# A change to a kernel

A Trainium2 kernel in raw Bass. Each change is traced through the code before it is run; then its result is given, and at the end why.

## The inputs

From the reference program:

~~~python
kernel_name = 'mk_adj_resnorm_d4_adj_64_10cda7'
~~~

The reference program's inputs, by name, type and shape:

~~~text
x: float32 [4096, 64]
adj: float32 [4096, 4096]
L0_gnn_weight: float32 [4, 64, 64]
L1_gnn_W_gat: float32 [64, 64]
L1_gnn_a_gat: float32 [128, 1]
L1_gnn_w_ih_e: float32 [192, 128]
L1_gnn_w_hh_e: float32 [192, 64]
L1_gnn_b_ih_e: float32 [192]
L1_gnn_b_hh_e: float32 [192]
L1_gnn_w_ih_n: float32 [192, 64]
L1_gnn_w_hh_n: float32 [192, 64]
L1_gnn_b_ih_n: float32 [192]
L1_gnn_b_hh_n: float32 [192]
L2_gnn_weight: float32 [64, 64]
L2_gnn_bias: float32 [64]
L3_gnn_weight: float32 [64, 64]
L3_gnn_bias: float32 [64]
~~~

## The kernel

This version passes the check below. Parts that the changes do not touch are left out, as marked.

~~~python
from contextlib import ExitStack
import numpy as np
import concourse.bass as bass
from concourse import mybir
ALU = mybir.AluOpType
ACT = mybir.ActivationFunctionType
# ... lines 7 to 12 stand in the diff
N = 4096
F = 64
NB = N // P
QC = 1024
NQ = N // QC
GB = 4
NS = NB // GB
# ... lines 20 to 25 stand in the diff
LEAK = 0.2
NEG_INF = 9.0e15
# ... lines 28 to 38 left out
def adjacency_stack(nc, adjT, x, xT, cheb_w, gatWT, gat_a2, wieT, wheT, bie, bhe, winT, whnT, bin_, bhn,
# ... lines 40 to 42 left out
    ctx = ExitStack()
    with ctx:
        def sb(name, shape, dt=F32):
            return ctx.enter_context(nc.sbuf_tensor(name, shape, dt))
        def sem(name):
# ... lines 48 to 53 stand in the diff
        room_f = sb("room_f", [P, CB, F])
        stage_words = sb("stage_words", [P, 2 * GB * P])
        turn_in = sb("turn_in", [P, QC])
        node_words = sb("node_words", [P, 3 * NB])
        diag = node_words[:, 0:NB]
        degrees = node_words[:, NB:3 * NB].rearrange("p (b n) -> p b n", n=2)
# ... lines 60 to 65 stand in the diff
        offdiag_b = sb("offdiag_b", [P, P], BF16)
        ones = sb("ones", [P, 32], BF16)
# ... lines 68 to 83 left out
        w_score = sb("w_score", [P, 2])
        gat_a_sb = sb("gat_a_sb", [F, 2])
        w2_sb = sb("w2_sb", [P, 2 * F])
        w2_before = sb("w2_before", [P, 2 * F])
# ... lines 88 to 94 left out
        def carve(words, reset=None):
            if reset is not None:
                at[0] = reset
            a = at[0]
            at[0] += words
            assert at[0] <= WORK, at[0]
            return work[:, a:a + words]
# ... lines 102 to 117 left out
        codes = codes_words.bitcast(U8).rearrange("p (t k c) -> p t k c", t=2, k=GB)
        totals = stage_words[:]
# ... lines 120 to 130 stand in the diff
        edge_T = carve(2 * P)
        carve(2 * P)
        assert at[0] == 13 * QC
        hid = carve(CB * 8 * F).rearrange("p (c g n) -> p c g n", c=CB, g=2)
# ... lines 135 to 141 stand in the diff
        assert at[0] <= WORK - 2 * QC
# ... lines 143 to 154 stand in the diff
        aggT = carve(N // 2)
        angles = carve(3 * QC).rearrange("p (u c) -> p u c", u=3)
        fold_odd = carve(8 * HALF).rearrange("p (i c) -> p i c", c=HALF)
# ... lines 158 to 211 left out
        for I, order in ORDERS:
# ... lines 213 to 270 left out
        PAIRS = 2 * NS
        L2_TILES = [(Q, s) for part in ((1, 2, 3, 0), (4, 5), (6, 7)) for Q in (0, 1) for s in part]
# ... lines 273 to 278 stand in the diff
        GROUPS = ((0, 1), (2,), (3,))
        ROOT_AT, SCALE_AT = (21, 29), (22, 30)
# ... lines 281 to 287 stand in the diff
                eng.wait_ge(decay_used, i - DECAYS + 1)
        def dve_decays(i):
            return max(i - ACT_ONLY, 0)
        block = ctx.enter_context(nc.Block())
        loaded = [sem(f"loaded{r}") for r in range(RING)]
# ... lines 293 to 322 left out
        normed = [sem(f"normed{l}") for l in range(3)]
        out_stored = sem("out_stored")
# ... lines 325 to 332 stand in the diff
        rect_ready = sem("rect_ready")
        pair_used = sem("pair_used")
        sums_copied = [sem(f"sums_copied_{e}") for e in ("dve", "act")]
        hT_ready = sem("hT_ready")
        hT_copied = sem("hT_copied")
        scores_ready = sem("scores_ready")
        scores_read = sem("scores_read")
        shares_made = sem("shares_made")
        shares_spread = sem("shares_spread")
        sums_weighted = sem("sums_weighted")
        hid_ready = sem("hid_ready")
        hid_read = sem("hid_read")
# ... lines 345 to 354 left out
        h2T_copied = sem("h2T_copied")
        support_ready = sem("support_ready")
        support_read = sem("support_read")
# ... lines 358 to 444 left out
        for a in tiles:
# ... lines 446 to 459 left out
            last_use[a.slot] = a.t
            a.room = ring[:, a.slot] if a.slot < RING else spare[:, a.slot - RING]
# ... lines 462 to 469 stand in the diff
        def later_after(chain, j):
            return NB * chain + j + 1
        def codes_after(n):
            return (NS + 1) * (n // NS) + n % NS + 2
# ... lines 474 to 476 left out
        def _(sp):
            def wait_for_last_use(t):
                a = tiles[t]
                sp.wait_ge(tile_multiplied, t + 1)
                sp.wait_ge(row_added, rows_after(a))
                if a.p == 0:
                    sp.wait_ge(mask_made, 2 * (a.n + 1))
                if a.counts:
                    sp.wait_ge(tile_signed, a.n + 1)
                if a.chain:
                    sp.wait_ge(later_made, later_after(a.order, min(GB * (a.s + 1), NB - 1)))
            for a in tiles:
# ... lines 489 to 492 left out
                sp.dma_start(a.room, adj_slots[:, a.g:a.g + 1, :, a.q:a.q + 1, :].rearrange(
                    "p a k b c -> p (a k) (b c)")).then_inc(tile_in[a.slot], 16)
                if a.t == 2:
                    for i in range(2):
# ... lines 497 to 507 stand in the diff
                sp.wait_ge(decay_act, n)
# ... lines 509 to 515 stand in the diff
                    wait_for_codes_read(i - RING + 1)
                for t in range(2):
                    sp.wait_ge(codes_stored[t], (NS * NQ // 2 + Q * NS + s + 1) * 16)
                src = codes_dram[Q * NS + s:Q * NS + s + 1].rearrange("a h p n -> p (a h) n")
                sp.dma_start(code_in[:, r].rearrange("p h k c -> p h (k c)"), src).then_inc(code_loaded[r], 16)
            def load_edges(u):
                if u.off:
                    b = u.rows[0]
                    sp.dma_start(u.edges, adj_slots[:, b // GB, b % GB, u.I, :]).then_inc(edges_in[u.row], 16)
                    return
                for h, b in enumerate(u.rows):
                    src = u.columns(adj_slots[:, b // GB, b % GB, u.I, :], h)
                    sp.dma_start(u.edges[:, h * HALF:(h + 1) * HALF].rearrange("p (t c) -> p t c", t=2), src).then_inc(
                        edges_in[u.row], 16)
            def load_strip(quad):
                u = units[quad_ends[quad]]
                for t in range(2):
                    first = t * HALF + u.part % 2 * 2 * P
                    if u.off:
                        src = adj_slots[:, u.I * 2:(u.I + 1) * 2, :, u.J:u.J + 1, first:first + 2 * P].rearrange(
                            "p g k b c -> p (g k) (b c)")
                        sp.dma_start(strip_part(quad, t), src).then_inc(strip_in[quad % 2], 16)
                        continue
                    for g in range(2):
# ... lines 540 to 546 stand in the diff
                load_edges(u)
            sp.wait_ge(decay_used, SLOTS - 2)
            for u in units[2:4]:
                load_edges(u)
            wait_for_codes_read(SLOTS)
# ... lines 552 to 555 left out
            for done, kind, i in sorted(turns):
                if kind == 0:
                    sp.wait_ge(gathered, done)
                    load_edges(units[i])
                if kind == 1:
                    sp.wait_ge(mirror_weighted, quad_turns[i - 2])
# ... lines 562 to 623 left out
        def _(pe):
            def first(n):
# ... lines 626 to 630 left out
                for c in range(8):
                    b = n * 8 + c
                    part = xT_parts[n // 2][:, b % (NB // 2) * P:(b % (NB // 2) + 1) * P]
# ... lines 634 to 642 left out
            def add_base(a):
                u, bank = a.t % 2, 2 + 4 * (a.q % 2)
# ... lines 645 to 686 left out
            for a in tiles:
# ... lines 688 to 697 left out
                for pair in range(2):
                    for h in range(2):
                        start, stop = a.s == 0 and pair == 0, a.s == NS - 1 and pair == 1
                        cols = slice(h * HALF, (h + 1) * HALF)
# ... lines 702 to 723 left out
            pe.sem_inc(pair_used, 2)
            pe.wait_ge(turn_read, turns0)
            pe.wait_ge(rows_read, 1)
            def turn_h(n):
                pe.wait_ge(normed[0], n + 1)
                if n:
                    pe.wait_ge(hid_read, n * CB)
                for c in range(CB):
                    mm = nc.tensor.transpose(ps[0:F, 6 + c // 4, (c % 4) * P:(c % 4 + 1) * P], X[:, n * CB + c, :],
                                             ident[:])
# ... lines 734 to 744 stand in the diff
                pe.wait_ge(hT_copied, n + 1)
                pe.wait_ge(shares_made, n + 1)
                for c in range(CB):
                    mm = nc.tensor.matmul(ps[:, 6 + c // 4, (c % 4) * P:(c % 4 + 1) * P],
                                          shares[:, c].rearrange("p n f -> p (n f)"), ident[:], start=True, stop=True)
                mm.then_inc(shares_spread, 1)
            def hidden(n, blocks):
# ... lines 752 to 760 stand in the diff
                                     skip_group_check=True)
                    nc.tensor.matmul(ps[:, bank, 4 * F:7 * F], weighted_in[:, cols], w_att[:], start=False, stop=True,
                                     skip_group_check=True).then_inc(hid_ready, 1)
            def turn_rows(n):
# ... lines 765 to 782 stand in the diff
                pe.wait_ge(support_read, NQ)
                pe.wait_ge(edge_turned, NQ + 4)
                nc.tensor.matmul(ps[:, 4, 0:F], edge_T[:, 0:P], w2_before[:, F:2 * F], start=True, stop=True)
                nc.tensor.matmul(ps[:, 4, F:2 * F], edge_T[0:F, P:2 * P], w2_sb[0:F, 0:F], start=True,
                                 stop=True).then_inc(support_ready, 1)
# ... lines 788 to 794 stand in the diff
                        score(q - 1)
                    if q and m == 7:
# ... lines 797 to 810 stand in the diff
                        start = m == 0 and i == 0
                        stop = m == PAIRS - 1 and i == 1
                        rows = X[:, g * GB + k, :]
# ... lines 814 to 830 stand in the diff
                split_first = Q < 2
                blocks = range(1 if split_first and s == 0 else 0, GB)
                opens, closes = s == (1 if split_first else 0), s == NS - 1
                if s == 0 and not split_first or closes and split_first:
                    pe.wait_ge(part_made[1][2], NQ + 1)
                else:
                    pe.wait_ge(part_made[1][2], s // 2 + 1)
                pe.wait_ge(decay_act, i + 1)
                pe.wait_ge(decay_pool, i + 1)
                if dve_decays(i + 1):
# ... lines 841 to 847 stand in the diff
                    pe.wait_ge(bias_raised, 1)
# ... lines 849 to 884 left out
            def turn_sides(g):
# ... lines 886 to 892 left out
                for n in GROUPS[g]:
                    for c in range(GB):
                        for h in range(2):
                            row, bank = (32 * n, 2 + h) if g == 0 else (32 * h, 7)
# ... lines 897 to 973 left out
            def gather(u):
# ... lines 975 to 980 left out
                for h, b in enumerate(u.rows):
# ... lines 982 to 986 left out
                    for t in range(2):
                        cols = slice(u.targets[h] * 2 * P, (u.targets[h] + 1) * 2 * P)
# ... lines 989 to 1019 left out
            def turn_sums(n):
                for j in range(GB):
                    for h in range(2):
                        cols = slice(n * HALF + j * P, n * HALF + (j + 1) * P)
# ... lines 1024 to 1056 left out
        def copy_product(act, n):
            last = tiles[n * NS]
            act.wait_ge(tile_multiplied, (n + 1) * NS)
            if n:
# ... lines 1061 to 1078 stand in the diff
        @block.scalar
        def _(act):
            def put(dst, src):
                act.dma_start(dst, src).then_inc(consts_in, 16)
            act.dma_start(X[:], x).then_inc(x_in, 16)
# ... lines 1084 to 1101 left out
            def read_base(q):
                bank = 2 + 4 * (q % 2)
# ... lines 1104 to 1133 left out
            def copy_counts(n, q):
                row = 32 * q
                act.wait_ge(counts_made, (n + 1) * NS)
                if n:
                    act.wait_ge(counts_turned, n)
                nc.scalar.activation(count_in, ps[:, 6:8, :].rearrange("p h c -> p (h c)"), ACT.Copy).then_inc(
                    counts_copied, 1)
                act.wait_ge(counts_copied, 2 * n + 1)
                nc.scalar.activation(count_in[0:1, :], totals[row:row + 1, :], ACT.Copy).then_inc(counts_copied, 1)
# ... lines 1143 to 1158 left out
            def copy_sums(n):
                act.wait_ge(pair_used, (n + 1) * PAIRS + 2)
# ... lines 1161 to 1167 stand in the diff
                    act.wait_ge(hid_ready, n * CB)
                nc.scalar.activation(hT[0:F, :], ps[0:F, 6:8, :].rearrange("p h c -> p (h c)"), ACT.Copy).then_inc(
                    hT_copied, 1)
# ... lines 1171 to 1174 left out
            def read_hidden(n, blocks):
                if n:
# ... lines 1177 to 1183 stand in the diff
            def new_state(n):
                act.wait_ge(new_raw, n + 1)
# ... lines 1186 to 1190 left out
            def copy_rows(n):
                act.wait_ge(h2T_ready, n + 1)
                if n:
                    act.wait_ge(support_ready, n)
# ... lines 1195 to 1201 stand in the diff
                    nc.scalar.activation(edge_T[0:F, 1:P], h2T[0:F, 1:P], ACT.Copy).then_inc(edge_turned, 1)
                    nc.scalar.activation(edge_T[0:F, P:2 * P], h2T[0:F, 0:1].broadcast_to([F, P]), ACT.Copy).then_inc(
                        edge_turned, 1)
            def wrap_edge():
                act.wait_ge(support_ready, NQ)
                act.wait_ge(h2T_copied, NQ)
                nc.scalar.activation(edge_T[F:P, 0:1], h2T[F:P, 4 * P - 1:4 * P], ACT.Copy).then_inc(edge_turned, 1)
                nc.scalar.activation(edge_T[F:P, 1:P], h2T[F:P, 3 * P:4 * P - 1], ACT.Copy).then_inc(edge_turned, 1)
            def read_supports(n):
                act.wait_ge(support_ready, n + 1)
# ... lines 1212 to 1218 stand in the diff
                if m:
                    act.wait_ge(rest_made[1][m - 1], n + 1)
                else:
                    act.wait_ge(support_read, n + 1)
                rows = support[:] if n < NQ else support[:, 0:1, :]
                nc.scalar.activation(parts2[:, blocks, m * F:(m + 1) * F], rows, ACT.Copy).then_inc(
                    part_made[1][m], 1)
            def make_decays(i):
                blocks = 3 if i < ACT_ONLY else 2
                act.wait_ge(code_loaded[i % RING], (i // RING + 1) * 16)
                wait_for_room(act, i)
                Q, s = L2_TILES[i]
                first = 1 if s == 0 and Q < 2 else 0
                if first:
                    act.wait_ge(codes_made, codes1_after(NQ * PAIRS - 1))
                    nc.scalar.activation(first_decay[:, Q, :].rearrange("p (h c) -> p h c", h=2), code_in[:, i % RING, :, 0, :],
                                         ACT.Relu, bias=bits_bias[:], scale=CODE_STEP)
                nc.scalar.activation(decay[i % DECAYS][:, first:blocks, :].rearrange("p k (h c) -> p k h c", h=2),
                                     code_in[:, i % RING, :, first:blocks, :].rearrange("p h k c -> p k h c"), ACT.Relu,
                                     bias=bits_bias[:], scale=CODE_STEP).then_inc(decay_act, 1)
            def make_codes1(q, m):
                n, u = q * PAIRS + m, m % 2
                act.wait_ge(later_made, later_after(NQ + q, 2 * m + 1))
                act.wait_ge(codes_stored[u], (NS * NQ // 2 + n // 2) * 16)
# ... lines 1243 to 1246 left out
                two = later1[:, 2 * u:2 * u + 2, :].rearrange("p j c -> p (j c)")
# ... lines 1248 to 1250 left out
                act.dma_start(codes_dram[q * NS + m // 2, 1][:, u * QC:(u + 1) * QC], codes1[:, u]).then_inc(
                    codes_stored[u], 16)
# ... lines 1253 to 1263 stand in the diff
                        copy_sums(q - 1)
                    if q and m == 1:
                        copy_h(q - 1)
                    if q and m == 4:
                        exps(q - 1)
                    if q >= 2 and m == 7:
# ... lines 1270 to 1281 stand in the diff
                    if q and m == 15:
# ... lines 1283 to 1290 stand in the diff
                    act.wait_ge(sum2_turned, Q)
                else:
                    act.wait_ge(hid_ready, NB)
                nc.scalar.activation(sums2_in[Q][:, HALF:QC], ps[:, 2 * Q + 1, :], ACT.Copy).then_inc(sum2_copied, 1)
# ... lines 1295 to 1302 left out
            def copy_nodes(n):
                act.wait_ge(uv_ready, n + 1)
                cols = slice(n * QC, (n + 1) * QC)
                banks = ps[:, 2 * n:2 * n + 2, :].rearrange("p h c -> p (h c)")
# ... lines 1307 to 1309 left out
            def copy_first_signs():
                act.wait_ge(sides_turned, 1)
                act.wait_ge(sign_rows_set, 3)
                for n in GROUPS[0]:
                    row = ps[32 * n:32 * n + 1, 2:4, :].rearrange("p h c -> p (h c)")
                    nc.scalar.activation(signs_w[n][0:1, :], row, ACT.Copy, scale=-2.0 * FAR).then_inc(signs_copied, 1)
                    nc.scalar.activation(signs_m[n][0:1, :], row, ACT.Copy).then_inc(signs_copied, 1)
            def copy_signs(n):
                act.wait_ge(sides_turned, n)
                for h in range(2):
                    row, cols = ps[32 * h:32 * h + 1, 7, :], slice(h * HALF, (h + 1) * HALF)
# ... lines 1321 to 1369 left out
            def copy_last_nodes(h):
                act.wait_ge(uv_ready, 4 + h)
                cols = slice(3 * QC + h * HALF, 3 * QC + (h + 1) * HALF)
# ... lines 1373 to 1425 left out
            def size_roots(i):
                two = slice(2 * i * CB, 2 * (i + 1) * CB)
# ... lines 1428 to 1431 left out
            def size_decay(i):
                two = slice(2 * i * CB, 2 * (i + 1) * CB)
# ... lines 1434 to 1472 left out
        def _(dve):
# ... lines 1474 to 1481 left out
            def norm_sums(n, squares):
# ... lines 1483 to 1488 left out
                rows = Y[:, blocks, :]
# ... lines 1490 to 1639 left out
            read_turned(turns0 - 1)
            norm()
# ... lines 1642 to 1658 stand in the diff
                count = [first]
# ... lines 1660 to 1671 left out
            def copy_sums(n):
                dve.wait_ge(pair_used, (n + 1) * PAIRS + 2)
# ... lines 1674 to 1680 stand in the diff
            reset, update, new_in, new_hid = (hid[:, :, :, i * F:(i + 1) * F] for i in range(4))
            def cut_own_edges(n):
# ... lines 1683 to 1689 left out
                V.tensor_tensor(degrees[:, blocks, :], degrees[:, blocks, :], own_link, ALU.subtract).then_inc(
                    degree_steps, 1)
            def score_gate(n):
                step = gate_step(n, 0)
# ... lines 1694 to 1700 stand in the diff
                step(V.scalar_tensor_tensor(e, scores, LEAK, scores, ALU.mult, ALU.max))
# ... lines 1702 to 1731 left out
            def update_gate(n):
                step = gate_step(n, 19)
                dve.wait_ge(new_made, n + 1)
                hidden = X[:, n * CB:(n + 1) * CB, :].unsqueeze(2).broadcast_to([P, CB, 2, F])
# ... lines 1736 to 1741 left out
            def end_gate(n):
# ... lines 1743 to 1746 left out
                V.tensor_tensor(Y[:, blocks, :], gate[:, :, 0, :], X[:, blocks, :], ALU.add).then_inc(layer1_sum, 1)
            def centre_rows(l, n):
# ... lines 1749 to 1751 left out
                step(V.tensor_reduce(stats[:, 0, blocks], Y[:, blocks, :], AX_X, ALU.add))
                step(V.tensor_scalar(stats[:, 1, blocks], stats[:, 0, blocks], 1.0 / F, None, ALU.mult))
                step(V.tensor_tensor(Y[:, blocks, :], Y[:, blocks, :],
                                     stats[:, 1, blocks].unsqueeze(2).broadcast_to(wide), ALU.subtract))
# ... lines 1756 to 1761 stand in the diff
                    var_made[l], 1)
            def scale_rows1(n):
# ... lines 1764 to 1767 left out
                V.tensor_tensor(Y[:, blocks, :], Y[:, blocks, :],
                                stats[:, 5, blocks].unsqueeze(2).broadcast_to(wide), ALU.mult).then_inc(normed[1], 1)
            def rest2(n, m):
                blocks = slice(n * CB, (n + 1) * CB) if n < NQ else slice(0, 1)
                rows = support[:] if n < NQ else support[:, 0:1, :]
                dve.wait_ge(part_made[1][m], n + 1)
                if m:
                    dve.wait_ge(rest_made[1][0], n + 1)
                V.tensor_tensor(rows, rows, parts2[:, blocks, m * F:(m + 1) * F], ALU.subtract).then_inc(
                    rest_made[1][m], 1)
            def raise_bias():
                dve.wait_ge(support_read, NQ + 1)
                V.scalar_tensor_tensor(b2_sb[:], ps[:, 4, F:2 * F], 2.0, b2_sb[:], ALU.mult, ALU.add).then_inc(
                    bias_raised, 1)
            def open_chain(q):
                if q:
                    dve.wait_ge(codes_made, codes1_after(q * PAIRS - 2))
# ... lines 1785 to 1793 left out
                                       ALU.add).then_inc(later_made, 1)
# ... lines 1795 to 1801 stand in the diff
                        open_chain(q)
                    if s // 2 == q:
                        mine = own_blocks(ring[:, r], s % 2, pair)
                        V.tensor_tensor(own, mine, ident[:].unsqueeze(1).broadcast_to([P, 2, P]),
# ... lines 1806 to 1810 left out
                        dve.wait_ge(later_made, later_after(NQ + q, min(2 * m + 2, NB - 1)))
                        V.tensor_tensor(mine, mine, offdiag[:].unsqueeze(1).broadcast_to([P, 2, P]),
                                        ALU.mult).then_inc(diag_cut, 1)
                        dve.wait_ge(pair_used, q * PAIRS + m + 1)
# ... lines 1815 to 1817 left out
                    else:
                        extend_chain(q, 2 * m, edges[:, 0, HALF:QC])
                        dve.wait_ge(pair_used, q * PAIRS + m + 1)
# ... lines 1821 to 1823 left out
                    dve.wait_ge(later_made, later_after(NQ + q, min(2 * m + 2, NB - 1)))
                    dve.wait_ge(negs_made, q * PAIRS + m + 1)
# ... lines 1826 to 1856 left out
            def make_decays(i):
                dve.wait_ge(code_loaded[i % RING], (i // RING + 1) * 16)
                wait_for_room(dve, i)
                V.tensor_scalar(decay[i % DECAYS][:, 2, :].rearrange("p (h c) -> p h c", h=2),
                                code_in[:, i % RING, :, 2, :], CODE_STEP, CODE_STEP, ALU.mult, ALU.add).then_inc(decay_dve, 1)
# ... lines 1862 to 1900 left out
            def scale2_rows(g):
                narrow = [P, CB, F - 1]
                for n in GROUPS[g]:
                    rows = slice(n * CB, (n + 1) * CB)
                    V.tensor_tensor(U[:, rows, 0:F - 1], Y[:, rows, 1:F], stats[:, 9, rows].unsqueeze(2).broadcast_to(narrow),
                                    ALU.mult).then_inc(ext_steps, 1)
                for n in GROUPS[g]:
                    rows = slice(n * CB, (n + 1) * CB)
# ... lines 1909 to 2044 left out
            def sum_move(n):
# ... lines 2046 to 2048 left out
                if n % 2:
                    two = slice((n - 1) * CB, (n + 1) * CB)
                    V.tensor_scalar(stats[:, 1, two], stats[:, 1, two], TINY_SIZE, None, ALU.max).then_inc(
                        size_raised, 1)
            def move_size(i):
                two = slice(2 * i * CB, 2 * (i + 1) * CB)
# ... lines 2055 to 2061 left out
            def move_scale(i):
                two = slice(2 * i * CB, 2 * (i + 1) * CB)
# ... lines 2064 to 2186 left out
def kernel(**inputs):
# ... lines 2188 to 2196 left out
    rows = np.empty((N, F), np.float32)
    rows[node_order()] = result.results[0]["out_nodes"].transpose(1, 0, 2).reshape(N, F)
    return rows
~~~

## The check

Each version is built for the chip and then run in the instruction-level simulator with its race detector on. The run must end, and the outputs must be finite and agree with the reference within bounds. A version can fail by a data race, a semaphore race, a deadlock, NaN or inf, wrong values, a read of memory that it has not written, or a refusal by the build. The simulator fills memory that was never written with NaN and refuses most reads of bytes that still belong to an earlier tile.

## Change 1, to the kernel above

~~~diff
--- before.py
+++ after.py
@@ -7,6 +7,7 @@
 AX_X = mybir.AxisListType.X
 F32 = mybir.dt.float32
 BF16 = mybir.dt.bfloat16
+F32R = mybir.dt.float32r
 I16 = mybir.dt.int16
 U8 = mybir.dt.uint8
 P = 128
@@ -20,6 +21,7 @@
 HALF = 512
 CB = QC // P
 RING = 4
+RING1 = 3
 SLOTS = NQ * NS
 RING0 = 6
 EPS = 1e-5
@@ -48,6 +50,9 @@
             return ctx.enter_context(nc.semaphore(name))
         ps = ctx.enter_context(nc.psum_tensor("ps", [P, 8, HALF], F32))
         WORK = 26 * 1024
+        with ExitStack() as under:
+            under.enter_context(nc.sbuf_tensor("ring_low", [P, RING1, GB, QC], F32))
+            less = under.enter_context(nc.sbuf_tensor("less", [P, 2, 2, QC], F32R))
         ring = sb("ring", [P, RING, GB, QC])
         X = sb("X", [P, NB, F])
         Y = sb("Y", [P, NB, F])
@@ -60,6 +65,9 @@
         sides = node_words[:, 0:NB]
         edge_sum = sb("edge_sum", [P, NB])
         stats = sb("stats", [P, 10, NB])
+        with ExitStack() as under:
+            more = under.enter_context(nc.sbuf_tensor("more", [P, 2, 2, QC], F32R))
+            parts = under.enter_context(nc.sbuf_tensor("parts", [P, NB, 2 * F], F32R))
         work = sb("work", [P, WORK])
         ident = sb("ident", [P, P])
         offdiag = sb("offdiag", [P, P])
@@ -120,11 +128,8 @@
         base = base_words.bitcast(BF16).rearrange("p (h q c) -> p h q c", h=2, q=NQ)
         spare = work[:, WORK - 2 * GB * QC:WORK].rearrange("p (r k c) -> p r k c", r=2, k=GB)
         assert at[0] <= WORK - 2 * GB * QC
-        more_words = carve(2 * 2 * QC // 2, 0)
-        less_words = carve(2 * 2 * QC // 2)
-        more, less = (w.bitcast(BF16).rearrange("p (t k c) -> p t k c", t=2, k=2) for w in (more_words, less_words))
-        parts = carve(NB * 3 * F // 2).bitcast(BF16).rearrange("p (b n) -> p b n", n=3 * F)
-        gate_words = carve(CB * 2 * F)
+        decay_words = [carve(2 * QC, 0), carve(2 * QC)]
+        carve(NB * 2 * F)
         parts2 = carve(NB * 3 * F // 2).bitcast(BF16).rearrange("p (b n) -> p b n", n=3 * F)
         weighted_in = carve(QC)
         h2T = carve(HALF)
@@ -135,7 +140,8 @@
         negs_words = carve(2 * 2 * QC)
         negs = negs_words.rearrange("p (t k c) -> p t k c", t=2, k=2)
         hT = carve(QC)[0:F + 1, :]
-        shares = carve(CB * P).rearrange("p (c n f) -> p c n f", c=CB, n=2)
+        gate_words = carve(CB * 2 * F)
+        shares = gate_words.rearrange("p (c n f) -> p c n f", c=CB, n=2)
         small = carve(16 * 2 * CB).rearrange("p (i c n) -> p i c n", i=16, c=CB)
         own = carve(2 * P).rearrange("p (k c) -> p k c", k=2)
         codes1 = carve(2 * 2 * HALF // 4).bitcast(U8).rearrange("p (t n) -> p t n", t=2)
@@ -143,12 +149,12 @@
         later1 = stage_words[:].bitcast(BF16).rearrange("p (j c) -> p j c", c=HALF)
         gate = gate_words.rearrange("p (c g f) -> p c g f", c=CB, g=2)
         code_in = ring[:, 0].rearrange("p k c -> p (k c)").bitcast(U8).rearrange("p (r h k c) -> p r h k c", r=4, h=2, k=GB)
-        decay_rooms = [work[:, WORK - 2 * QC:WORK], ring[:, 1, 0:2, :].rearrange("p k c -> p (k c)"), more_words, less_words]
+        decay_rooms = [work[:, WORK - 2 * QC:WORK], ring[:, 1, 0:2, :].rearrange("p k c -> p (k c)"), *decay_words]
         decay = [w.bitcast(I16).rearrange("p (k c) -> p k c", k=GB) for w in decay_rooms]
         DECAYS = len(decay)
         first_decay = stage_words[:].bitcast(I16).rearrange("p (q c) -> p q c", q=2)
         support = room_f
-        square_rooms = [None, gate_words[:, 0:CB * F].rearrange("p (c f) -> p c f", f=F), room_f[:]]
+        square_rooms = [None, room_f[:], room_f[:]]
         SIGN_ROWS = slice(96, 98)
         U_COLS = 2 * F
         fold_hi = carve(4 * HALF, 0).rearrange("p (i c) -> p i c", c=HALF)
@@ -273,6 +279,16 @@
         L2_TILES += [(Q, s) for Q in (2, 3) for s in range(NS)]
         def ends_at(Q):
             return L2_TILES.index((Q, NS - 1))
+        def tail_quarter(n):
+            return n == NQ - 1
+        def score_bank(n):
+            return 5 if tail_quarter(n) else 6
+        def hid_banks(n):
+            return 3 if tail_quarter(n) else 2
+        def hid_bank(n, c):
+            return 8 - hid_banks(n) + c % hid_banks(n)
+        def row_bank(n):
+            return 4 if n >= 2 else 7
         SUM_AT, READ_AT, SPREAD_AT = (15, 17, 25), (17, 19, 27), (18, 20, 28)
         TURN_AT, OUT_AT = (22, 23, 30), (24, 25)
         FOLD_BANKS = (0, 2, 4, 7)
@@ -281,7 +297,7 @@
         ACT_ONLY = 12
         def wait_for_room(eng, i):
             if i == 1:
-                eng.wait_ge(pair_used, 2 + 2 * (SLOTS - RING + 2))
+                eng.wait_ge(pair_used, used1(SLOTS - 2))
             if i in (2, 3):
                 eng.wait_ge(pair_used, 2 + 2 * SLOTS)
             if i >= DECAYS:
@@ -325,8 +341,8 @@
         rows_turned = sem("rows_turned")
         rows_read = sem("rows_read")
         gat_ready = sem("gat_ready")
-        part_made = [[sem(f"part{m}_made{l}") for m in range(3)] for l in (1, 2)]
-        rest_made = [[sem(f"rest{m}_made{l}") for m in range(2)] for l in (1, 2)]
+        part_made = [[sem(f"part{m}_made{l}") for m in range(3 if l == 2 else 1)] for l in (1, 2)]
+        rest_made = [[sem(f"rest{m}_made{l}") for m in range(2 if l == 2 else 1)] for l in (1, 2)]
         diag_cut = sem("diag_cut")
         diag_steps = sem("diag_steps")
         negs_made = sem("negs_made")
@@ -462,8 +478,12 @@
         slot_after = last_use[0:RING]
         def waits_for_tile(eng, a):
             eng.wait_ge(tile_in[a.slot], a.arrived)
+        def slot1(q, s):
+            return (q * NS + s + 1) % RING1
         def loads(q, s):
-            return (q * 2 + s // RING + 1) * 16
+            return ((q * NS + s) // RING1 + 1) * 16
+        def used1(T):
+            return 2 + 2 * (T + 1)
         ROWS_SEEN = (1, 2, 2)
         def rows_after(a):
             return SLOTS * sum(ROWS_SEEN[0:a.p]) + ROWS_SEEN[a.p] * (a.t % SLOTS + 1)
@@ -497,11 +517,11 @@
                         sp.dma_start(xT_parts[i], xT[:, i * (N // 2):(i + 1) * (N // 2)]).then_inc(xT_in[i], 16)
             for q in range(NQ):
                 for s in range(NS):
-                    r, g = s % RING, s
-                    if q == 0 and s < RING:
-                        wait_for_last_use(slot_after[s])
+                    r, g = slot1(q, s), s
+                    if q == 0 and s < RING1:
+                        wait_for_last_use(slot_after[r])
                     else:
-                        sp.wait_ge(pair_used, q * PAIRS + (2 + 2 * (s - RING + 1)))
+                        sp.wait_ge(pair_used, used1(q * NS + s - RING1))
                     sp.dma_start(ring[:, r], adj_slots[:, g:g + 1, :, q:q + 1, :].rearrange(
                         "p a k b c -> p (a k) (b c)")).then_inc(loaded[r], 16)
             def wait_for_codes_read(n):
@@ -509,7 +529,7 @@
                 sp.wait_ge(decay_pool, n)
                 if dve_decays(n):
                     sp.wait_ge(decay_dve, dve_decays(n))
-            sp.wait_ge(pair_used, 2 + 2 * (SLOTS - RING + 1))
+            sp.wait_ge(pair_used, used1(SLOTS - 3))
             for i, (Q, s) in enumerate(L2_TILES):
                 r = i % RING
                 if i >= RING:
@@ -540,7 +560,7 @@
                         src = adj_slots[:, u.I * 2 + g, 2:GB, u.J, first:first + 2 * P]
                         sp.dma_start(strip_part(quad, t)[:, 2 * g:2 * g + 2, :], src).then_inc(strip_in[quad % 2], 16)
             for r in (2, 3):
-                sp.wait_ge(pair_used, 2 + 2 * (SLOTS - RING + r + 1))
+                sp.wait_ge(pair_used, used1(SLOTS - 1))
                 load_strip(r - 2)
             wait_for_codes_read(SLOTS - 2)
             for u in units[0:2]:
@@ -734,11 +754,12 @@
                 mm.then_inc(hT_ready, 1)
             def score(n):
                 for copied in sums_copied:
-                    pe.wait_ge(copied, 2 * (n + 1))
+                    pe.wait_ge(copied, 3 * (n + 1))
+                pe.wait_ge(hT_copied, n + 1)
                 if n:
                     pe.wait_ge(hid_read, n * CB)
                 for c in range(CB):
-                    mm = nc.tensor.matmul(ps[:, 5, 2 * c:2 * c + 2], turn_in[:, c * P:(c + 1) * P], w_score[:],
+                    mm = nc.tensor.matmul(ps[:, score_bank(n), 2 * c:2 * c + 2], turn_in[:, c * P:(c + 1) * P], w_score[:],
                                           start=True, stop=True)
                 mm.then_inc(scores_ready, 1)
             def spread_shares(n):
@@ -752,9 +773,11 @@
                 pe.wait_ge(sums_weighted, n + 1)
                 pe.wait_ge(scores_read, n + 1)
                 for c in blocks:
-                    bank, cols = 5 + c % 3, slice(c * P, (c + 1) * P)
-                    if c >= 3:
-                        pe.wait_ge(hid_read, n * CB + c - 2)
+                    bank, cols, banks = hid_bank(n, c), slice(c * P, (c + 1) * P), hid_banks(n)
+                    if c >= banks:
+                        pe.wait_ge(hid_read, n * CB + c - banks + 1)
+                    if c == 1 and 2 <= n + 1 < NQ:
+                        pe.wait_ge(support_read, n)
                     nc.tensor.matmul(ps[:, bank, :], hT[:, cols], w_hid[:].rearrange("p g n -> p (g n)"),
                                      start=True, stop=True)
                     nc.tensor.matmul(ps[:, bank, 0:3 * F], turn_in[:, cols], w_edge[:], start=False, stop=True,
@@ -765,18 +788,20 @@
                 pe.wait_ge(normed[1], n + 1)
                 if n:
                     pe.wait_ge(support_read, n)
+                if n < 2:
+                    pe.wait_ge(sums_weighted, n + 2)
                 for j in range(CB // 2):
                     two = Y[:, n * CB + 2 * j:n * CB + 2 * j + 2, :].rearrange("p c f -> p (c f)")
-                    mm = nc.tensor.transpose(ps[:, 4, j * P:(j + 1) * P], two, ident[:])
+                    mm = nc.tensor.transpose(ps[:, row_bank(n), j * P:(j + 1) * P], two, ident[:])
                 mm.then_inc(h2T_ready, 1)
             def supports(n):
                 pe.wait_ge(h2T_copied, n + 1)
                 for j in range(CB // 2):
-                    mm = nc.tensor.matmul(ps[:, 4, j * P:(j + 1) * P], h2T[:, j * P:(j + 1) * P], w2_sb[:], start=True,
+                    mm = nc.tensor.matmul(ps[:, row_bank(n), j * P:(j + 1) * P], h2T[:, j * P:(j + 1) * P], w2_sb[:], start=True,
                                           stop=True)
                     if n or j:
                         before = h2T[:, (j - 1) * P:j * P] if j else edge_T[:, 0:P]
-                        mm = nc.tensor.matmul(ps[:, 4, j * P:j * P + F], before, w2_before[:, 0:F], start=False, stop=True,
+                        mm = nc.tensor.matmul(ps[:, row_bank(n), j * P:j * P + F], before, w2_before[:, 0:F], start=False, stop=True,
                                               skip_group_check=True)
                 mm.then_inc(support_ready, 1)
             def first_support():
@@ -788,7 +813,7 @@
             for q in range(NQ):
                 for m in range(PAIRS):
                     s, pair = divmod(m, 2)
-                    g, r = s, s % RING
+                    g, r = s, slot1(q, s)
                     if q and m == 0:
                         turn_h(q - 1)
                     if q and m == 2:
@@ -797,14 +822,14 @@
                         spread_shares(q - 1)
                     if q >= 2 and m == 9:
                         turn_rows(q - 2)
-                    if q and m == 10:
-                        hidden(q - 1, range(4))
-                    if q >= 2 and m == 11:
+                    if q >= 2 and m == 10:
                         supports(q - 2)
                     if q and m == 11:
+                        hidden(q - 1, range(4))
+                    if q and m == 12:
                         hidden(q - 1, range(4, CB))
                     if q == 0 and m % 4 == 0:
-                        pe.wait_ge(part_made[0][2], s // 2 + 1)
+                        pe.wait_ge(rest_made[0][0], s // 2 + 1)
                     pe.wait_ge(rect_ready, q * PAIRS + m + 1)
                     for i in range(2):
                         k = 2 * pair + i
@@ -814,17 +839,20 @@
                         for h in range(2):
                             cols = slice(h * HALF, (h + 1) * HALF)
                             if start and q:
-                                pe.wait_ge(sums_copied[h], 2 * q - 1)
+                                pe.wait_ge(sums_copied[h], 3 * q - 2)
                             nc.tensor.matmul(ps[0:F, h, :], rows, ring[:, r, k, cols], start=start, stop=stop)
                             nc.tensor.matmul(ps[F:P, h, :], rows, negs[:, pair, i, cols], start=start, stop=stop)
+                    for i in range(2):
+                        k = 2 * pair + i
+                        start = m == 0 and i == 0
+                        stop = m == PAIRS - 1 and i == 1
+                        for t, masks in enumerate((more, less)):
                             if start and q:
-                                pe.wait_ge(sums_copied[h], 2 * q)
-                            for t in range(3):
-                                part = parts[:, g * GB + k, t * F:(t + 1) * F]
-                                nc.tensor.matmul(ps[0:F, 2 + h, :], part, more[:, pair, i, cols],
-                                                 start=start and t == 0, stop=stop and t == 2)
-                                mm = nc.tensor.matmul(ps[F:P, 2 + h, :], part, less[:, pair, i, cols],
-                                                      start=start and t == 0, stop=stop and t == 2)
+                                pe.wait_ge(sums_copied[0], 3 * q - 1 + t)
+                            for h in range(2):
+                                cols = slice(h * HALF, (h + 1) * HALF)
+                                mm = nc.tensor.matmul(ps[:, 2 + 2 * t + h, :], parts[:, g * GB + k, :],
+                                                      masks[:, pair, i, cols], start=start, stop=stop)
                     mm.then_inc(pair_used, 1)
             def decayed(i):
                 Q, s = L2_TILES[i]
@@ -841,7 +869,7 @@
                     pe.wait_ge(decay_dve, dve_decays(i + 1))
                 if opens and Q < 2:
                     for copied in sums_copied:
-                        pe.wait_ge(copied, 2 * NQ)
+                        pe.wait_ge(copied, 3 * NQ)
                 if opens and Q == 2:
                     pe.wait_ge(hid_read, NB)
                     pe.wait_ge(support_read, NQ + 1)
@@ -1061,18 +1089,10 @@
                 act.wait_ge(turned, n)
             nc.scalar.activation(turn_in[:, HALF:QC], ps[:, last.banks + 1, :], ACT.Copy).then_inc(product_copied, 1)
         def split_act(act):
-            for t in range(NQ + 2):
-                for m in range(3):
-                    n = t - m
-                    if 0 <= n < NQ:
-                        blocks = slice(n * CB, (n + 1) * CB)
-                        if m == 0:
-                            act.wait_ge(normed[0], n + 1)
-                        else:
-                            act.wait_ge(rest_made[0][m - 1], n + 1)
-                        rest = (Y if m else X)[:, blocks, :]
-                        nc.scalar.activation(parts[:, blocks, m * F:(m + 1) * F], rest, ACT.Copy).then_inc(
-                            part_made[0][m], 1)
+            for n in range(NQ):
+                blocks = slice(n * CB, (n + 1) * CB)
+                act.wait_ge(normed[0], n + 1)
+                nc.scalar.activation(parts[:, blocks, 0:F], X[:, blocks, :], ACT.Copy).then_inc(part_made[0][0], 1)
         def norm_act(act):
             act.wait_ge(norm0_steps, NQ * NORM_SUMS + 1)
             nc.scalar.activation(stats[:, 4, :], stats[:, 3, :], ACT.Sqrt).then_inc(roots_taken, 1)
@@ -1161,7 +1181,10 @@
                 if n:
                     act.wait_ge(hid_ready, n * CB)
                 nc.scalar.activation(weighted_in[:, HALF:QC], ps[:, 1, :], ACT.Copy).then_inc(sums_copied[1], 1)
-                nc.scalar.activation(turn_in[:, HALF:QC], ps[:, 3, :], ACT.Copy).then_inc(sums_copied[1], 1)
+                for t in range(2):
+                    mine, other = slice(t * F, (t + 1) * F), slice((1 - t) * F, (2 - t) * F)
+                    nc.scalar.activation(turn_in[mine, :], ps[other, 2 + 2 * t:4 + 2 * t, :].rearrange(
+                        "p h c -> p (h c)"), ACT.Copy).then_inc(sums_copied[1], 1)
             def copy_h(n):
                 act.wait_ge(hT_ready, n + 1)
                 if n:
@@ -1177,7 +1200,7 @@
                     act.wait_ge(layer1_sum, n)
                 for c in blocks:
                     act.wait_ge(hid_ready, n * CB + c + 1)
-                    halves = ps[:, 5 + c % 3, :].rearrange("p (g n) -> p g n", g=2)
+                    halves = ps[:, hid_bank(n, c), :].rearrange("p (g n) -> p g n", g=2)
                     nc.scalar.activation(hid[:, c, :, 0:2 * F], halves[:, :, 0:2 * F], ACT.Tanh, scale=0.5)
                     nc.scalar.activation(hid[:, c, :, 2 * F:4 * F], halves[:, :, 2 * F:4 * F], ACT.Copy).then_inc(
                         hid_read, 1)
@@ -1195,7 +1218,7 @@
                     act.wait_ge(h2T_copied, n)
                     nc.scalar.activation(edge_T[F:P, 0:P], h2T[F:P, 3 * P:4 * P], ACT.Copy).then_inc(edge_turned, 1)
                     act.wait_ge(edge_turned, n + 3)
-                nc.scalar.activation(h2T, ps[:, 4, :], ACT.Copy).then_inc(h2T_copied, 1)
+                nc.scalar.activation(h2T, ps[:, row_bank(n), :], ACT.Copy).then_inc(h2T_copied, 1)
                 if n == 0:
                     act.wait_ge(h2T_copied, 1)
                     nc.scalar.activation(edge_T[0:F, 0:1], h2T[0:F, 0:1], ACT.Copy, scale=0.0).then_inc(edge_turned, 1)
@@ -1212,7 +1235,7 @@
                 if n:
                     act.wait_ge(part_made[1][2], n)
                 rows = support[:] if n < NQ else support[:, 0:1, :]
-                nc.scalar.activation(rows.rearrange("p c f -> p (c f)"), ps[:, 4, 0:HALF if n < NQ else F], ACT.Copy,
+                nc.scalar.activation(rows.rearrange("p c f -> p (c f)"), ps[:, row_bank(n), 0:HALF if n < NQ else F], ACT.Copy,
                                      scale=CODE_SCALE).then_inc(support_read, 1)
             def part2(n, m):
                 blocks = slice(n * CB, (n + 1) * CB) if n < NQ else slice(0, 1)
@@ -1253,11 +1276,12 @@
             for q in range(NQ):
                 for m in range(PAIRS):
                     s, pair = divmod(m, 2)
-                    act.wait_ge(loaded[s % RING], loads(q, s))
+                    r = slot1(q, s)
+                    act.wait_ge(loaded[r], loads(q, s))
                     if s // 2 == q:
                         act.wait_ge(diag_cut, m + 1)
                     act.wait_ge(pair_used, q * PAIRS + m + 1)
-                    nc.scalar.activation(negs[:, pair], ring[:, s % RING, 2 * pair:2 * pair + 2, :], ACT.Relu,
+                    nc.scalar.activation(negs[:, pair], ring[:, r, 2 * pair:2 * pair + 2, :], ACT.Relu,
                                          scale=-1.0).then_inc(negs_made, 1)
                     make_codes1(q, m)
                     if q and m == 0:
@@ -1270,12 +1294,12 @@
                         root1(q - 2)
                     if q >= 2 and m == 9:
                         copy_rows(q - 2)
-                    if q and m == 10:
-                        read_hidden(q - 1, range(4))
-                    if q >= 2 and m == 11:
+                    if q >= 2 and m == 10:
                         read_supports(q - 2)
                         part2(q - 2, 0)
                     if q and m == 11:
+                        read_hidden(q - 1, range(4))
+                    if q and m == 12:
                         read_hidden(q - 1, range(4, CB))
                     if q >= 2 and m == 13:
                         part2(q - 2, 1)
@@ -1283,8 +1307,8 @@
                         new_state(q - 1)
                     if q >= 2 and m == 15:
                         part2(q - 2, 2)
-                    if q == NQ - 1 and m in (12, 14):
-                        make_decays((m - 12) // 2)
+                    if q == NQ - 1 and m in (14, 15):
+                        make_decays(m - 14)
             def copy_sums2(Q):
                 act.wait_ge(decay_used, ends_at(Q) + 1)
                 if Q:
@@ -1642,17 +1666,11 @@
             dve.wait_ge(rows_turned, 1)
             V.tensor_copy(edge_sum[:], ps[:, 2, 0:NB]).then_inc(rows_read, 1)
             def split():
-                for t in range(NQ + 1):
-                    for m in range(2):
-                        n = t - m
-                        if 0 <= n < NQ:
-                            blocks = slice(n * CB, (n + 1) * CB)
-                            dve.wait_ge(part_made[0][m], n + 1)
-                            if m:
-                                dve.wait_ge(rest_made[0][0], n + 1)
-                            V.tensor_tensor(Y[:, blocks, :], (Y if m else X)[:, blocks, :],
-                                            parts[:, blocks, m * F:(m + 1) * F], ALU.subtract).then_inc(
-                                                rest_made[0][m], 1)
+                for n in range(NQ):
+                    blocks = slice(n * CB, (n + 1) * CB)
+                    dve.wait_ge(part_made[0][0], n + 1)
+                    V.tensor_tensor(parts[:, blocks, F:2 * F], X[:, blocks, :], parts[:, blocks, 0:F].bitcast(F32),
+                                    ALU.subtract).then_inc(rest_made[0][0], 1)
             split()
             V.memset(hT[F:F + 1, :], 1.0)
             def gate_step(n, first):
@@ -1674,7 +1692,11 @@
                 if n:
                     dve.wait_ge(hid_ready, n * CB)
                 V.tensor_copy(weighted_in[:, 0:HALF], ps[:, 0, :]).then_inc(sums_copied[0], 1)
-                V.tensor_copy(turn_in[:, 0:HALF], ps[:, 2, :]).then_inc(sums_copied[0], 1)
+                for t in range(2):
+                    mine = slice(t * F, (t + 1) * F)
+                    dve.wait_ge(sums_copied[1], 3 * n + 2 + t)
+                    V.tensor_tensor(turn_in[mine, :], ps[mine, 2 + 2 * t:4 + 2 * t, :].rearrange("p h c -> p (h c)"),
+                                    turn_in[mine, :], ALU.add).then_inc(sums_copied[0], 1)
             wide = [P, CB, F]
             scores, num, linked, e, top, ex, ex0, z, wt = (small[:, i] for i in (8, 0, 1, 2, 3, 4, 5, 6, 7))
             own_link = small[:, 9]
@@ -1694,7 +1716,7 @@
                 blocks = slice(n * CB, (n + 1) * CB)
                 dve.wait_ge(degree_steps, 3 * (n + 1))
                 dve.wait_ge(scores_ready, n + 1)
-                V.tensor_copy(scores, ps[:, 5, 0:2 * CB].rearrange("p (c n) -> p c n", n=2)).then_inc(scores_read, 1)
+                V.tensor_copy(scores, ps[:, score_bank(n), 0:2 * CB].rearrange("p (c n) -> p c n", n=2)).then_inc(scores_read, 1)
                 dve.wait_ge(scores_read, n + 1)
                 step(V.tensor_copy(num, degrees[:, blocks, :]))
                 step(V.tensor_scalar(linked, num, 0.0, None, ALU.is_gt))
@@ -1756,6 +1778,8 @@
             def row_spread(l, n):
                 step = row_step(l, n, 3)
                 blocks = slice(n * CB, (n + 1) * CB)
+                if l == 1 and n:
+                    dve.wait_ge(part_made[1][2], n)
                 step(V.tensor_tensor(square_rooms[l], Y[:, blocks, :], Y[:, blocks, :], ALU.mult))
                 step(V.tensor_reduce(stats[:, 2, blocks], square_rooms[l], AX_X, ALU.add))
                 V.tensor_scalar(stats[:, 3, blocks], stats[:, 2, blocks], 1.0 / F, EPS, ALU.mult, ALU.add).then_inc(
@@ -1795,7 +1819,7 @@
             for q in range(NQ):
                 for m in range(PAIRS):
                     s, pair = divmod(m, 2)
-                    r = s % RING
+                    r = slot1(q, s)
                     dve.wait_ge(loaded[r], loads(q, s))
                     edges = ring[:, r, 2 * pair:2 * pair + 2, :]
                     if m == 0:
~~~

### Trace

1. The diff, in order.
   - Header and allocation: `F32R` and `RING1 = 3` are added. `less` is placed where ring slot 3 will lie. `more` and `parts` are placed where `work` begins.
   - Carves: `decay_words` and a 4096-word hole replace the bf16 `more`, `less` and `parts`. `gate_words` moves and shares bytes with `shares`. `square_rooms[1]` becomes `room_f`.
   - Helpers: `score_bank`, `hid_bank(s)`, `row_bank`, `slot1`, `loads`, `used1`. The `part_made`/`rest_made` lists of layer 1 shrink to one entry each.
   - SP: slot rotation, code-load wait, strip waits.
   - PE: `score`, `hidden`, `turn_rows`, `supports`, call positions, mask matmuls into banks 2 to 5, `3*NQ` waits.
   - ACT: `split_act`, `copy_sums`, bank names, call positions.
   - DVE: `split`, `copy_sums`, score bank, a `row_spread` wait, slot names.

2. Do the aliases land exactly? `ring_low` is 3·4·1024·4 = 48 KiB and `less` is 2·2·1024·4 = 16 KiB. The ring is 64 KiB from the same base, so `less` is slot 3. `more` is 4096 words and `parts` is 32·128 = 4096 words, so they cover `work[0:8192]`. The old carves were 2048+2048+3072+1024 = 8192 words. The new ones are 4096+4096. Later offsets hold, since `shares` (1024) gives way to `gate_words` (1024). Total space does not grow.

3. Slot rotation. T=0 goes to slot 1, T=1 to slot 2, T=2 to slot 0, each with `loads` 16. T=3 goes to slot 1 with 32, after `used1(0)` = 4, which is the initial 2 plus both pairs of tile 0. T=29 is slot 0, T=30 slot 1, T=31 slot 2. Code loads into slot 0 wait for `used1(29)` = 62. Decay room 1 in slot 1 waits for `used1(30)` = 64. The strips wait for 66, which also covers `less`. Decay rooms 2 and 3 lie in `more` and wait for `2 + 2 * SLOTS` = 66. All match.

4. Can `less` be written over a first-phase tile still being read in slot 3? SP no longer loads that slot. DVE reaches the masks after `read_turned(turns0 - 1)`, `norm()` and `rows_turned`, which follow the products and row sums. The sign and mask readers of that tile are partly in left-out lines; the printed ones show no open path.

5. Split arithmetic. ACT writes the F32R high part into `parts[..., 0:F]`. DVE waits `part_made[0][0]` and writes `X - high` into `F:2F`. PE waits `rest_made[0][0]` at `s // 2 + 1`: m=0 needs 1, m=4 needs 2, m=12 needs 4, and each quarter holds 8 blocks, or two s. Both operands of the mask matmul are F32R, with 128 output rows and 512 columns, one bank.

6. Does the recombination give the old `turn_in`? Banks 2,3 hold high in rows 0:64 and low in 64:128 for `more`; banks 4,5 do so for `less`. ACT with t=0 moves rows 64:128 into `turn_in[0:64]`, and DVE adds rows 0:64. With t=1 ACT moves rows 0:64 of banks 4,5 into `turn_in[64:128]`, and DVE adds rows 64:128. Both sums are high plus low. DVE has one PSUM input, which is legal.

7. Counts there. ACT gives three increments and DVE three. DVE waits `3 * n + 2 + t`: for n=0, 2 then 3, exactly after ACT's matching copy. While ACT reads banks 4,5, DVE is in 2,3, so no bank × quadrant is shared; the Trainium skill's PSUM page makes even two reads collide. PE at q=1 waits 1 for banks 0 and 1, then DVE's 2 and 3 for the mask banks. At q=3 these are 7, 8, 9. The DVE increment also carries ACT's read.

8. DVE now waits for ACT in `copy_sums`. Could that be a cycle? ACT calls it after `make_codes1(q, 0)`, which needs `later_made` of DVE's trip 0. The chain is extended before the masks, and DVE's call is not among the printed lines ahead of them. It stands in left-out lines, so no cycle is shown.

9. Banks 6 and 7. `turn_h` fills both; `score` now waits `hT_copied` before writing bank 6. `spread_shares` follows `shares_made`, hence the score read. `turn_rows(0)` at q=2, m=9 writes bank 7 after `sums_weighted` 2, the weighting of quarter 1. `hidden(1)` c=0 takes bank 6; c=1 takes bank 7 after `support_read` 1. `hidden(2)` waits 2. For c=2 the wait is `hid_read` n·8+1, so c=0 has been read. `turn_h` next waits `hid_read` n·8.

10. Does the earlier `sums_weighted` wait at m=9 hang? Spreading is at m=7. ACT's trip 9 blocks in `copy_rows`, so DVE must weight before trip 10's `negs_made` wait. The weighting call is left out; its place between 7 and the old m=10 consumer leaves room, but is not proved.

11. Hidden second half moved from m=11 to 12. ACT's trip 12 needs DVE's chain of trip 12 before reading it. A DVE gate call at trip 11 would hang, one at 12 or later would not. `new_state` is at 15, which fits a later call. That line is left out too.

12. Tail. `score(3)` uses bank 5 after `sums_copied` 12 from both engines. `hidden(3)` uses 5, 6, 7. `turn_rows(2)` uses bank 4, which now held `less` sums, with no direct wait. The first decayed tile (0, 1) opens with `3 * NQ`, and `score(3)` waits the same. A call after either is safe; its exact place is left out.

13. `room_f` as square room. `row_spread(1, n)` waits `part_made[1][2]` ≥ n, so the supports of n−1 are split. `read_supports(n)` follows `normed[1]` n+1, after the squares were read. For n=1 the needed increment comes at q=2, m=15, before q=3. For n=3 it needs `rest2(2, 1)` earlier on DVE; the L2 order takes supports 0 to 2 first, which agrees.

14. `gate` over `shares`. PE's spread reads `shares` before `sums_weighted`, then `hidden`, `new_raw`, `new_made`, and only then does `update_gate` proceed. The next quarter's shares follow `end_gate` on DVE. The printed chain holds.

15. Early decays. `make_decays(0)` at m=14 has seen `pair_used` 63 ≥ 62; `make_decays(1)` at m=15 has seen 64. Neither blocks on a later PE pair.

16. Weighing. No printed line yields a fault. The riskiest new access is the mask sums in banks 4 and 5, closed by `pe.wait_ge(sums_copied[0], 3 * q - 1 + t)` and the tail's `3 * NQ`. The remaining risk is a hang from unchanged DVE call positions. The forecast is a pass.

Verdict before the run: it passes the check (chance of passing: 77 in 100).

### Result

The version passed the check.

## Why change 1 passed

A near version failed with a data race:

~~~text
RaceCondition: Single-core race (core 0)
WRITE(room_f) without proper synchronization with prior op READ(room_f) which is Activation instruction #475, but this WRITE is only synchronized with Activation instructions through #472.
Prior Instruction I-7975 : ACT Activation wait:S[rest1_made2]>=3 out=[dt.bfloat16@work_set+19584:[[53248, 128], [192, 8], [1, 64]]] in=[dt.float32@room_f_set:[[512, 128], [1, 512]], 0, 1, 0] func=ActivationFunctionType.Copy  update:S[part2_made2]++1
[cut]
~~~

From that version to this one:

~~~diff
--- before.py
+++ after.py
@@ -1779,4 +1779,6 @@
                 step = row_step(l, n, 3)
                 blocks = slice(n * CB, (n + 1) * CB)
+                if l == 1 and n:
+                    dve.wait_ge(part_made[1][2], n)
                 step(V.tensor_tensor(square_rooms[l], Y[:, blocks, :], Y[:, blocks, :], ALU.mult))
                 step(V.tensor_reduce(stats[:, 2, blocks], square_rooms[l], AX_X, ALU.add))
~~~

The change sets `square_rooms[1]` to `room_f[:]`, and `support = room_f`. The squares of layer 1 therefore share bytes with the supports that ACT splits into `parts2`. DVE finishes `rest2(n - 1, 1)`, which raises `rest_made[1][1]`. ACT's `part2(n - 1, 2)` then still has to read `room_f`. DVE's own order says nothing about that ACT read.

The near version showed this. ACT `I-7975` waits on `rest1_made2` >= 3 and raises `part2_made2`, so it is `part2(2, 2)`. A later write to `room_f` was synchronized with ACT only through #472, while this read is #475. The message does not name the writer. It is likely the squaring in `row_spread(1, 3)`, since the two added lines are the whole difference.

`dve.wait_ge(part_made[1][2], n)` closes it. For n=3 it asks for 3, which `part2(2, 2)` itself raises; n=1 and n=2 ask for the last reads of supports 0 and 1. In the other direction, `turn_rows(n)` waits for `normed[1]` at n+1, so `read_supports(n)` writes only after the squares were reduced. The rule, that a shared buffer is rewritten only after a wait that covers its last reader on another engine, comes from the code and the message. Before the change the squares lay in `gate_words`, apart from `support`.

On a chip. No chip run of this version is shown, and a pass in the simulator leaves that open.

The trace in hindsight. The forecast was right. Step 13 decided it: it found the squares in `room_f`, named `part_made[1][2]` ≥ n as the guard, and noted that n=3 needs `rest2(2, 1)` earlier on DVE. Step 16 gave the mask sums in banks 4 and 5 as the riskiest access, while the near version broke at `room_f`. Steps 4, 8, 10, 11, 12 and the order claimed in step 13 rested partly on left-out call positions. The pass settles these for the simulator: no cycle through the new DVE wait on ACT, no hang at trips 9 to 12, and no race on bank 4 or slot 3.

To carry over. When scratch space moves into a buffer that another engine reads in several passes, find the last of those reads and check that the new writer comes after a wait that covers this read, in the tail as well as in the loop.
